# A change to a kernel

A Trainium2 kernel in raw Bass. Each change is traced through the code before it is run; then its result is given, and at the end why.

## The inputs

The reference program's inputs, by name, type and shape:

~~~text
x: float32 [6250, 64]
src: int32 [206250]
dst: int32 [206250]
edge_attr_48: float32 [206250, 48]
edge_type_3: int32 [206250]
L0_gnn_u: float32 [1, 16]
L0_gnn_W1: float32 [112, 256]
L0_gnn_b1: float32 [256]
L0_gnn_W2: float32 [256, 64]
L0_gnn_b2: float32 [64]
L1_gnn_W: float32 [128, 64]
L1_gnn_b: float32 [64]
L2_gnn_W_att: float32 [64, 512]
L2_gnn_att_src: float32 [8, 64]
L2_gnn_att_dst: float32 [8, 64]
L2_gnn_bias_att: float32 [64]
L2_gnn_W1: float32 [64, 128]
L2_gnn_b1: float32 [128]
L2_gnn_W2: float32 [128, 64]
L2_gnn_b2: float32 [64]
L2_gnn_ln1_g: float32 [64]
L2_gnn_ln1_b: float32 [64]
L2_gnn_ln2_g: float32 [64]
L2_gnn_ln2_b: float32 [64]
L3_gnn_W_rel: float32 [3, 64, 64]
L3_gnn_W_self: float32 [64, 64]
L3_gnn_b_self: float32 [64]
~~~

## The kernel

This version passes the check below. Parts that the changes do not touch are left out, as marked.

~~~python
import concourse.bass as bass
from concourse import mybir
from contextlib import ExitStack
f32, i32, bf16 = mybir.dt.float32, mybir.dt.int32, mybir.dt.bfloat16
ALU = mybir.AluOpType
ACT = mybir.ActivationFunctionType
X = mybir.AxisListType.X
P = 128
D = 64
FE = 48
HEADS = 8
HD = HEADS * D
HALF = 26
NACC = 4
JB = 7
# ... lines 16 to 34 left out
ZB = 10
LN_EPS = 1e-5
def rows_of(n):
    a = n // 16 * 16
    return [(0, a), (a, n)] if a < n else [(0, n)]
class Chain:
    KINDS = ("c", "hw", "sw") + tuple(f"side{n}{t}" for n in range(4) for t in ("", "hw"))
# ... lines 42 to 45 left out
    def prepare(self):
        used = {s[2] for s in self.steps} | ({"c", "pace"} if self.loops else set())
        self.sem = {k: self.ctx.enter_context(self.nc.semaphore(f"{self.name}_{k}")) for k in sorted(used)}
# ... lines 49 to 54 left out
    def add(self, engine, fn, kind="c", n=1, join=False):
        self.steps.append((engine, fn, kind, n, join))
    def beside(self, engine, fn, dma=0, lane=0, join=False):
        assert not self.loops
        self.steps.append((engine, fn, f"side{lane}hw" if dma else f"side{lane}", dma or 1, join))
    def run(self, engine, eng):
        run_lanes([self], engine, eng)
    def emit(self, engine, eng, i):
        total, count = self.total(), dict.fromkeys(self.KINDS, 0)
        count["c"] = 1 if self.loops else 0
        before = "c"
        for n_step, (e, fn, kind, n, join) in enumerate(self.steps):
            if e == engine:
# ... lines 68 to 74 left out
                lanes = range(4) if join is True else join or (kind[4:5] if kind.startswith("side") else ())
# ... lines 76 to 108 left out
def build(nc, x, src, dst, edge_attr, edge_type, w0a, b0a, w0b, b0b, w1, b1, watt, att_s, att_d, batt, wf1, bf1, wf2,
          bf2, g1, be1, g2, be2, w3, b3, out):
    N, E = x.shape[0], src.shape[0]
    T = -(-E // (P * 2 * HALF)) * 2 * HALF
    EP = P * T
    J = -(-(N + 1) // (P * JB)) * JB
    NP = P * J
    HI = NP // P
    TF = E // P
    REST = E - TF * P
    DUMP = NP
    TAILE = E - (P - 1) * T
    PN, TAILN = N // J, N - N // J * J
    NB = NP // BD
# ... lines 123 to 125 left out
    TW = -(-T // P)
    TU = -(-T // QUAD)
# ... lines 128 to 130 left out
    KW4 = -(-(EP // P + NP // BN) // P)
# ... lines 132 to 134 left out
    assert TF == T - 1 and 0 < REST < P and 0 < TAILE <= T and HI <= P and PN == P - 1 and 0 < TAILN < J
    def dram(name, shape, dt=f32):
        return nc.dram_tensor(name, shape, dt).ap()
    acc_d = [dram(f"acc{k}", [NP + P, D]) for k in range(NACC)]
    h1_d = dram("h1_table", [NP, D])
    srcp_d = dram("src_padded", [EP + P], i32)
    dstp_d = dram("dst_padded", [EP + P], i32)
    srct_d = dram("src_by_column", [(T + HALF) * P])
    hx_d = dram("att_row_table", [NP, ROW])
    asd_d = dram("att_logit_table", [NP, 2 * HEADS])
    y3_d = dram("relation_table", [3 * NP, D])
    run_d = dram("running_sums", [EP, D])
    attout_d = dram("att_out_table", [NP, D])
# ... lines 148 to 151 left out
    cnt_d = dram("degree", [NP])
    end_d = dram("segment_end", [NP])
    quad_d = dram("quad_sums", [KP4, BN * D])
    keep_d = dram("quad_keep", [KP4])
    row_d = dram("quad_row_of_node", [NP])
    def per_node(t):
        return t.rearrange("(p j) f -> p j f", j=J)
    def per_edge(t):
        return t[0:EP, :].rearrange("(p t) f -> p t f", t=T)
    top = ExitStack()
    with top:
        def sb(name, shape, dt=f32, ctx=top):
            return ctx.enter_context(nc.sbuf_tensor(name, shape, dt))
        def sem(name, into=None):
            if into is None:
                return top.enter_context(nc.semaphore(name))
            into.append(nc.alloc_semaphore(name))
# ... lines 169 to 173 left out
        ps = [banks[:, b, :] for b in range(8)]
# ... lines 175 to 178 left out
        src_i = sb("src_i", [P, T], i32)
        same = sb("same_dst", [P, T])
        ident = sb("ident", [P, P])
        iota = sb("iota_row", [P, P])
        part_no = sb("partition_number", [P, 1])
        linkf = sb("link_dst", [P, 1])
# ... lines 185 to 194 left out
        def normalise(ch, dst_t, src_t, tmp, relu=True, gain=None, shift=None):
# ... lines 196 to 198 left out
            ch.add(V, lambda e, i: e.tensor_reduce(st[:, :], src_t[:, :, :], X, ALU.add))
            ch.add(V, lambda e, i: e.tensor_scalar(st[:, :], st[:, :], 1.0 / D, None, ALU.mult))
            ch.add(V, lambda e, i: e.tensor_tensor(dst_t[:, :, :], src_t[:, :, :], bc(s3, full), ALU.subtract))
            ch.add(V, lambda e, i: e.tensor_tensor(tmp[:, :, :], dst_t[:, :, :], dst_t[:, :, :], ALU.mult))
            ch.add(V, lambda e, i: e.tensor_reduce(st2[:, :], tmp[:, :, :], X, ALU.add))
            ch.add(V, lambda e, i: e.tensor_scalar(st2[:, :], st2[:, :], 1.0 / D, LN_EPS, ALU.mult, ALU.add))
            ch.add("scalar", lambda e, i: e.activation(st2[:, :], st2[:, :], ACT.Sqrt))
            ch.add(V, lambda e, i: e.reciprocal(st2[:, :], st2[:, :]))
            if relu:
                ch.add(V, lambda e, i: e.scalar_tensor_tensor(dst_t[:, :, :], dst_t[:, :, :], 0.0, bc(q3, full),
                                                              ALU.max, ALU.mult))
            else:
                ch.add(V, lambda e, i: e.tensor_tensor(dst_t[:, :, :], dst_t[:, :, :], bc(q3, full), ALU.mult))
            if gain is not None:
                ch.add(V, lambda e, i: e.tensor_tensor(dst_t[:, :, :], dst_t[:, :, :],
                                                       bc(gain[:, :].unsqueeze(1), full), ALU.mult))
                ch.add(V, lambda e, i: e.tensor_tensor(dst_t[:, :, :], dst_t[:, :, :],
# ... lines 216 to 230 left out
        def two_lanes(name, make):
            out = []
            for k, (lo, n) in enumerate(((0, 4), (4, JB - 4))):
                ch = chain(f"{name}{k}", J // JB)
                make(ch, k, lo, n, ps[4 * k:4 * k + 4])
                out.append(ch)
            return tuple(out)
        def transposes(src_t, width, n, bank):
            def fn(e, i):
                for j in range(n):
                    last = e.transpose(bank[0:width, j * P:(j + 1) * P], src_t[:, j, 0:width], ident[:, :])
# ... lines 242 to 248 left out
        srcs = sb("src_ints_and_floats", [P, 2 * (T + HALF)], f32, quads)
        src0, src0f = srcs[:, 0:T + HALF].bitcast(i32), srcs[:, T + HALF:2 * (T + HALF)]
        digits = sb("dst_digits", [P, 2 * T], f32, quads)
        dlo, dhi = digits[:, 0:T], digits[:, T:2 * T]
# ... lines 253 to 259 left out
        zero = sb("zero", [P, 1024], f32, l0)
        c0 = ExitStack()
        dst_i = sb("dst_i", [P, T], i32, c0)
        dtmp = sb("dst_tmp", [P, T], i32, c0)
        edge_d = sb("edge_of_runs", [P, 3], i32, c0)
        edge_f = sb("edge_of_runs_f", [P, 3], f32, c0)
        prevf = sb("prev_f", [P, 1], f32, c0)
        def load_runs(e, tile, flat):
            body = flat[0:(P - 1) * T].rearrange("(p t) -> p t", t=T)
            d = [e.dma_start(tile[a:b, :], body[a:b, :]) for a, b in rows_of(P - 1)]
            return d + [e.dma_start(tile[P - 1:P, 0:TAILE], flat[(P - 1) * T:E].unsqueeze(0))]
        def node_rows(e, tile, flat, back=False):
            body = flat[0:PN * J, :].rearrange("(p j) f -> p j f", j=J)
            pairs = [(tile[a:b, :, :], body[a:b, :, :]) for a, b in rows_of(PN)]
            pairs.append((tile[PN:PN + 1, 0:TAILN, :], flat[PN * J:N, :].unsqueeze(0)))
            return [e.dma_start(b, a) if back else e.dma_start(a, b) for a, b in pairs]
        ch = chain("setup")
        prev_d = sb("prev_d", [P, 1], i32, c0)
        def clear_floats(e, i):
            e.memset(xs[:, :, :], 0.0)
            e.memset(ident[:, :], 0.0)
            e.memset(lower[:, :], 1.0)
            e.memset(upper[:, :], 1.0)
            return e.memset(run[1][:, :, :], 0.0)
        ch.beside("gpsimd", clear_floats, lane=2)
        def clear(e, i):
            e.memset(src_i[:, :], 0)
            e.memset(dst_i[:, :], N)
            e.memset(src0[:, :], N)
            e.memset(zero[:, :], 0.0)
            e.memset(hist[:, :], 0.0)
            e.memset(prev_d[:, :], -1)
            return e.memset(edge_d[:, :], -1)
        ch.add("vector", clear)
        def zero_table(e, flat):
            w = flat.shape[1]
# ... lines 296 to 315 stand in the diff
                    e.dma_start(srcp_d[EP:EP + P].unsqueeze(0), src_i[0:1, 0:P]),
                    e.dma_start(dstp_d[EP:EP + P].unsqueeze(1), edge_d[:, 0:1])]
        ch.beside("sync", padded_out, 4, lane=1)
        def constants(e, i):
            e.iota(iota[:, :], [[1, P]], base=0, channel_multiplier=0, allow_small_or_imprecise_dtypes=True)
            e.iota(part_no[:, :], [[0, 1]], base=0, channel_multiplier=1, allow_small_or_imprecise_dtypes=True)
            e.iota(dumprow[:, :], [[0, 1]], base=DUMP, channel_multiplier=1, allow_small_or_imprecise_dtypes=True)
            e.affine_select(out=ident[:, :], in_=ident[:, :], compare_op=ALU.not_equal, fill=1.0, base=0,
                            pattern=[[-1, P]], channel_multiplier=1)
            e.affine_select(out=lower[:, :], in_=lower[:, :], compare_op=ALU.is_gt, fill=0.0, base=0,
                            pattern=[[-1, P]], channel_multiplier=1)
            return e.affine_select(out=upper[:, :], in_=upper[:, :], compare_op=ALU.is_gt, fill=0.0, base=0,
                                   pattern=[[1, P]], channel_multiplier=-1)
        ch.beside("gpsimd", constants, lane=2)
        V = "vector"
        def same_a(e, i):
            e.tensor_tensor(same[:, 1:T], dst_i[:, 1:T], dst_i[:, 0:T - 1], ALU.is_equal)
            e.tensor_tensor(same[:, 0:1], dst_i[:, 0:1], prev_d[:, :], ALU.is_equal)
            e.tensor_copy(edge_f[:, :], edge_d[:, :])
            e.tensor_copy(src0f[:, :], src0[:, :])
            return e.tensor_scalar(dtmp[:, :], dst_i[:, :], P - 1, None, ALU.bitwise_and)
        ch.add(V, same_a)
        ch.add(V, lambda e, i: e.tensor_copy(dlo[:, :], dtmp[:, :]))
        ch.add(V, lambda e, i: e.tensor_scalar(dtmp[:, :], dst_i[:, :], 7, None, ALU.logical_shift_right))
        ch.add(V, lambda e, i: e.tensor_copy(dhi[:, :], dtmp[:, :]))
# ... lines 341 to 347 stand in the diff
        NG = len(GROUPS)
        assert NG % 2 and 2 * HS % NACC == 0
        W0 = FE + 1
        ZA = -(-J // ZB)
        ZW = [min(ZB, J - a * ZB) * W0 for a in range(ZA)]
        HAT = ps[ZA - 1][:, 448:448 + HI]
        assert ZW[-1] <= 448 and ZA == 5
        nd = ExitStack()
        both = sb("both", [P, J, D + FE], f32, nd)
        part = sb("part", [P, J, D], f32, nd)
        cum = sb("cum", [P, P], f32, nd)
        before = sb("before", [P, 1], f32, nd)
        endf = sb("end_f", [P, J], f32, nd)
        cntz = sb("counted_on_pe", [P, J], f32, nd)
        hist_t = sb("hist_by_column", [P, HI], f32, nd)
        degf = sb("deg_f", [P, J], f32, nd)
        endtile_i = sb("tiles_through_i", [P, HEADS], i32, nd)
        block1 = sb("blocks_through", [P, HEADS], f32, nd)
        NC4 = P // BN
        cnt4 = sb("quad_edges", [P, NC4], f32, nd)
        num4_i = sb("quad_pieces_i", [P, NC4], i32, nd)
        num4 = sb("quad_pieces", [P, NC4], f32, nd)
        pad4 = sb("quad_padding", [P, NC4], f32, nd)
# ... lines 371 to 385 left out
        def z_out(e, i):
            for a in range(ZA):
# ... lines 388 to 394 left out
        tail0.add("tensor", lambda e, i: e.transpose(ps[5][0:HI, 0:P], hist_t[:, :], ident[:, :]))
# ... lines 396 to 402 left out
        tail0.add("sync", lambda e, i: [e.dma_start(end_d.rearrange("(a b) -> a b", b=P), cum[0:HI, :]),
                                        e.dma_start(cnt_d.rearrange("(a b) -> a b", b=P), hist[0:HI, :])], "hw", 2)
        tail0.add("sync", lambda e, i: [e.dma_start(endf[:, :], end_d.rearrange("(p j) -> p j", j=J)),
                                        e.dma_start(degf[:, :], cnt_d.rearrange("(p j) -> p j", j=J))], "hw", 2)
# ... lines 407 to 485 left out
        def quad_turn(e, i):
            for n in range(2):
                last = e.transpose(ps[5][:, n * KW4:(n + 1) * KW4], cum4[0:KW4, n, :], ident[0:KW4, 0:KW4])
# ... lines 489 to 498 left out
        tail0.add("sync", lambda e, i: [e.dma_start(row_d.rearrange("(a b) -> a b", b=P), node4[0:HI, :]),
                                        e.dma_start(keep_d.rearrange("(a b) -> a b", b=P), keep4[0:KW4, :])], "hw", 2)
        tail0.add("sync", lambda e, i: e.dma_start(row4_f[:, :], row_d.rearrange("(p j) -> p j", j=J)), "hw")
        tail0.add(V, lambda e, i: e.tensor_scalar(row4_i[:, :], row4_f[:, :], -float(BN), None, ALU.add))
        tail0.prepare()
        with ExitStack() as ctx:
# ... lines 505 to 514 left out
            dig = [sb(f"src_digits{h}", [P, NZ, ZA + 1], f32, ctx) for h in range(2)]
# ... lines 516 to 521 left out
            TT = -(-(T + HALF) // P)
            LOOPS = T // (2 * HALF)
# ... lines 524 to 531 left out
            place0 = [borrow(0, ZA * P, bf16).rearrange("p (a c) -> p a c", c=P) for k in range(2)]
# ... lines 533 to 535 left out
            digs = borrow(1, (HH + 1) * NZ * (ZA + 1))
            dig_v = digs[:, 0:HH * NZ * (ZA + 1)].rearrange("p (h r c) -> p h r c", r=NZ, c=ZA + 1)
            dig_i = borrow(1, HH * NZ, i32).rearrange("p (h r) -> p h r", r=NZ)
            dig_p, dig_j, dig_a = (borrow(1, HH * NZ).rearrange("p (h r) -> p h r", r=NZ) for n in range(3))
            src_z = src0f[:, 0:T].rearrange("p (h r) -> p h r", r=HALF)[:, :, HS:HALF]
# ... lines 541 to 546 left out
            s_add = [sem(f"l0_acc{k}") for k in range(NACC)]
            s_init, s_tail, s_pack = sem("l0_init"), sem("l0_tail"), sem("l0_packed")
            s_away, s_gap = sem("l0_digits_negated"), sem("l0_digit_distances")
            s_srow = [sem(f"l0_src_rows_loaded{h}") for h in range(2)]
            s_turn, s_turnc, s_turnst = (sem(f"l0_{n}") for n in ("src_turned", "src_turned_copied", "src_turned_stored"))
            assert TT * P >= T + HALF > (TT - 1) * P and 12 < TT < 17 and TT * P <= HS * P
            def turned_tiles(b):
                return range(4 * b, min(4 * b + 4, TT))
            def width(c):
                return min(P, T + HALF - c * P)
            attr_v = edge_attr[0:P * TF, :].rearrange("(p t) f -> p t f", t=TF)
            with nc.Block() as block:
                @block.sync
                def _(e):
                    def load(i, h, last=False):
                        e.wait_ge(s_pack, i * 2 + h + 1)
                        t0 = (i * 2 + h) * HALF
                        if last:
                            e.dma_start(attr[h][:, HALF - 1, :], zero[:, 0:FE]).then_inc(s_tail, 16)
                            e.wait_ge(s_tail, 16)
                            e.dma_start(attr[h][0:REST, HALF - 1, :], edge_attr[P * TF:E, :]).then_inc(s_tail, 16)
                            e.wait_ge(s_tail, 32)
                            e.dma_start(attr[h][:, 0:HALF - 1, :], attr_v[:, t0:TF, :]).then_inc(s_attr[h], 16)
                        else:
                            e.dma_start(attr[h][:, :, :], attr_v[:, bass.ds(t0, HALF), :]).then_inc(s_attr[h], 16)
                    def load_rows(i, h):
                        hh = i * 2 + h
# ... lines 574 to 586 stand in the diff
                    with e.Fori(0, LOOPS - 2) as i:
                        for h in range(2):
                            load(i + 1, h)
                            load_rows(i + 1, h)
                    load(LOOPS - 1, 0)
                    load_rows(LOOPS - 1, 0)
                    load(LOOPS - 1, 1, last=True)
                    load_rows(LOOPS - 1, 1)
                    load_rows(LOOPS, 0)
                    tail0.run("sync", e)
                @block.tensor
                def _(e):
# ... lines 599 to 607 stand in the diff
                        for c in turned_tiles(b):
# ... lines 609 to 614 stand in the diff
                        last.then_inc(s_hist, 1)
                    with e.Fori(0, LOOPS) as i:
                        for h in range(2):
                            hh = i * 2 + h
                            e.wait_ge(s_stage, hh + 1)
                            def sums(k):
                                lo, hi = GROUPS[k]
                                e.wait_ge(s_eq, hh * NG + k + 3)
                                e.wait_ge(s_val, hh * NG + k + 2)
                                if k == 0:
                                    e.wait_ge(s_pack, hh + 3)
                                for r in range(lo, hi):
                                    o = ps[6][:, (r - lo) * D:(r - lo + 1) * D]
                                    same_src = eq[(h + k) % 2][:, r - lo, :]
                                    last = e.matmul(o[:, 0:FE + 1], same_src, pack[h][:, r, :], start=True, stop=True)
                                last.then_inc(s_sum, 1)
                            def z_add(m):
                                e.wait_ge(s_spread, hh * NZ + m + 2)
                                for a in range(ZA):
                                    for n in range(SPLITS):
                                        last = e.matmul(ps[a][:, 0:ZW[a]], place0[(h * NZ + m) % 2][:, a, :],
                                                        spread0[(h * NZ + m) % 2][n].rearrange("p b f -> p (b f)")[:, 0:ZW[a]],
                                                        start=False, stop=False)
# ... lines 638 to 644 left out
                            sums(NG - 1)
                            for m in range(NG - 1, NZ):
                                z_add(m)
                    e.wait_ge(s_hot, HH * NG + 1)
                    counts(1)
                    e.wait_ge(s_psrc, (HH + 2) * NG + 1)
                    for a in range(ZA):
                        last = e.matmul(ps[a][:, :], ident[:, :], zero[:, 0:512], start=False, stop=True)
                    last.then_inc(s_hist, 1)
                    tail0.run("tensor", e)
                @block.vector
                def _(e):
                    e.tensor_copy(ps[7][:, 0:P], iota[:, :])
                    e.memset(digs[:, HH * NZ * (ZA + 1):(HH + 1) * NZ * (ZA + 1)], 0.0)
                    e.memset(ohlo[1][:, :, :], 0.0)
                    e.memset(ohhi[1][:, :, :], 0.0)
                    e.memset(one[:, :], 1.0)
                    for h in range(2):
                        e.memset(val[h][:, :, FE + 1:D], 0.0)
                        last = e.memset(pack[h][:, :, FE:FE + 1], 1.0)
                    last.then_inc(s_init, 1)
                    e.sem_inc(s_eq, 2)
                    e.sem_inc(s_hot, 1)
# ... lines 668 to 673 stand in the diff
                    e.wait_ge(s_digits, 2)
                    e.tensor_copy(dig_p, dig_i).then_inc(s_digits, 1)
                    e.wait_ge(s_digits, 3)
                    e.scalar_tensor_tensor(dig_j, dig_p, -float(J), src_z, ALU.mult, ALU.add).then_inc(s_digits, 1)
                    e.wait_ge(s_digits, 4)
                    e.tensor_scalar(dig_i, dig_j, 6554.0, None, ALU.mult).then_inc(s_digits, 1)
                    e.wait_ge(s_digits, 5)
                    e.tensor_scalar(dig_i, dig_i, 16, None, ALU.logical_shift_right).then_inc(s_digits, 1)
                    e.wait_ge(s_digits, 6)
                    e.tensor_copy(dig_a, dig_i).then_inc(s_digits, 1)
                    e.tensor_scalar(dig_p, dig_p, 1.0, None, ALU.add).then_inc(s_digits, 1)
                    e.wait_ge(s_digits, 8)
                    for a in range(ZA):
                        e.scalar_tensor_tensor(dig_v[:, :, :, a], dig_a, float(a), dig_p, ALU.is_equal, ALU.mult)
                    e.scalar_tensor_tensor(dig_v[:, :, :, ZA], dig_a, -float(ZB), dig_j, ALU.mult, ALU.add)\
                     .then_inc(s_digits, 1)
                    e.wait_ge(s_digits, 9)
                    e.tensor_scalar(dig_v[:, :, :, 0:ZA].rearrange("p h r c -> p (h r) c"),
                                    dig_v[:, :, :, 0:ZA].rearrange("p h r c -> p (h r) c"), -1.0, None, ALU.add)\
                     .then_inc(s_digits, 1)
                    def rest_one(hh, h):
                        e.wait_ge(s_high, 2 * hh + 1)
                        e.wait_ge(s_spread, hh * NZ + 1)
# ... lines 697 to 701 left out
                    def spread(hh, h, m):
# ... lines 703 to 707 left out
                        e.tensor_tensor(place0[b], bc(ps[7][:, 0:P].unsqueeze(1), [P, ZA, P]),
                                        bc(dig[h][:, m, 0:ZA].unsqueeze(2), [P, ZA, P]), ALU.is_equal)
                        for n, t in enumerate((pack[h][:, HS + m, :], left0[0][:, m, :], left0[1][:, m, :])):
                            last = e.scalar_tensor_tensor(spread0[b][n], bc(ps[7][:, 0:ZB].unsqueeze(2), [P, ZB, W0]),
                                                          dig[h][:, m, ZA:ZA + 1], bc(t.unsqueeze(1), [P, ZB, W0]),
# ... lines 713 to 727 left out
                                                           accum_out=dups[h][:, r:r + 1])
                                e.tensor_tensor(eq[m][:, 0:n, :], ps[5][:, 0:n * P].rearrange("p (r j) -> p r j", j=P),
                                                bc(sfs[h][:, lo:hi].unsqueeze(2), [P, n, P]), ALU.is_equal)\
                                 .then_inc(s_eq, 1)
                                if k == 0:
                                    rest_two(hh, h)
                                if k < NG - 1:
                                    spread(hh, h, k)
                            e.wait_ge(s_eq, (hh + 1) * NG + 2)
                            e.tensor_scalar(dups[h][:, :], dups[h][:, :], 0.0, None, ALU.is_equal).then_inc(s_dup, 1)
                            e.wait_ge(s_dup, hh * 3 + 1)
                            e.scalar_tensor_tensor(tgt[:, :], sfs[h][:, :], dumprow[:, 0:1], dups[h][:, :],
                                                   ALU.subtract, ALU.mult).then_inc(s_dup, 1)
                            e.wait_ge(s_dup, hh * 3 + 2)
                            e.tensor_scalar(tgt[:, :], tgt[:, :], dumprow[:, 0:1], None, ALU.add).then_inc(s_dup, 1)
                            e.wait_ge(s_dup, hh * 3 + 3)
                            e.wait_ge(s_vfree, hh + 1)
                            e.tensor_copy(idx[h][:, 0:HS], tgt[:, :]).then_inc(s_tgt, 1)
                            for m in range(NG - 1, NZ):
                                spread(hh, h, m)
                    e.wait_ge(s_hist, 2 * LOOPS + 3)
                    e.wait_ge(s_z, HH * NZ + 2)
                    e.wait_ge(s_dig, HH + 1)
# ... lines 751 to 759 stand in the diff
                        for c in turned_tiles(b):
# ... lines 761 to 766 stand in the diff
                        for n, t in enumerate((dlo, dhi)):
                            last = e.activation(away[n][:, :], t[:, bass.ds(hh * HALF, HALF)], ACT.Copy, scale=-1.0)
                        last.then_inc(s_away, 1)
                    def hots(hh, h, k):
                        a, b = HOTG[k]
                        if k == 0:
                            e.wait_ge(s_away, hh + 1)
                            e.wait_ge(s_hist, hh + 1)
                        e.wait_ge(s_hot, hh * NG + k + 1)
                        for n, w in enumerate((P, HI)):
                            for r in range(a, b):
                                last = e.activation(gap[n][:, r - a, :], iota[:, 0:w], ACT.Square, bias=away[n][:, r:r + 1])
                        last.then_inc(s_gap, 1)
                        e.wait_ge(s_gap, hh * NG + k + 1)
                        e.activation(ohlo[h][:, a:b, :], gap[0][:, 0:b - a, :], ACT.Relu, bias=one[:, 0:1], scale=-1.0)
                        e.activation(ohhi[h][:, a:b, :], gap[1][:, 0:b - a, :], ACT.Relu, bias=one[:, 0:1], scale=-1.0)\
                         .then_inc(s_hot, 1)
                    def rows(i, h, k):
                        lo, hi = GROUPS[k]
                        if k == 0:
                            e.wait_ge(s_srow[h], (i + 1) * 16)
                        e.wait_ge(s_eq, (i * 2 + h) * NG + k + 2)
                        e.copy(ps[5][:, 0:(hi - lo) * P], srow[h][:, lo * P:hi * P]).then_inc(s_psrc, 1)
                    def digits_of(hh, h):
                        e.wait_ge(s_spread, hh * NZ + 1)
                        e.copy(dig[1 - h][:, :, :], digs[:, bass.ds((hh + 1) * NZ * (ZA + 1), NZ * (ZA + 1))]
                               .rearrange("p (r c) -> p r c", c=ZA + 1)).then_inc(s_dig, 1)
                    e.wait_ge(s_digits, 10)
                    e.copy(dig[0][:, :, :], digs[:, 0:NZ * (ZA + 1)].rearrange("p (r c) -> p r c", c=ZA + 1)).then_inc(s_dig, 1)
                    rows(0, 0, 0)
                    with e.Fori(0, LOOPS) as i:
                        for h in range(2):
# ... lines 799 to 802 left out
                            e.copy(pack[h][:, :, 0:FE], attr[h][:, :, :]).then_inc(s_pack, 1)
                            e.wait_ge(s_pack, hh + 3)
                            e.wait_ge(s_left, 2 * hh + 1)
                            e.copy(high0[0], pack[h][:, HS:HALF, :]).then_inc(s_high, 1)
                            e.wait_ge(s_left, 2 * hh + 3)
                            e.copy(high0[1], left0[0]).then_inc(s_high, 1)
                            e.wait_ge(s_vfree, hh + 1)
                            for k, (lo, hi) in enumerate(GROUPS):
                                n = hi - lo
                                if k < NG - 1:
                                    rows(i, h, k + 1)
                                else:
                                    rows(i + h, 1 - h, 0)
                                e.wait_ge(s_sum, hh * NG + k + 1 + 2 * NG + 1)
                                e.copy(val[h][:, lo:hi, 0:FE + 1],
                                       ps[6][:, 0:n * D].rearrange("p (u f) -> p u f", f=D)[:, :, 0:FE + 1])\
                                 .then_inc(s_val, 1)
                                if k == 1:
                                    digits_of(hh, h)
                                if k == 0:
                                    negated(hh)
                                hots(hh, h, k)
                    tail0.run("scalar", e)
                @block.gpsimd
# ... lines 827 to 832 stand in the diff
                        for h in range(2):
                            hh = i * 2 + h
                            e.wait_ge(s_tgt, hh + 3)
                            e.wait_ge(s_val, (hh + 1) * NG + 2)
                            for r in range(HS):
                                q, k = divmod(h * HS + r, NACC)
                                e.wait_ge(s_add[k], (i * (2 * HS // NACC) + q) * 16 + 16)
                                e.sem_inc(s_acc, 1)
                                e.indirect_dma_start(acc_d[k], bass.IndirectOffsetOnAxis(ap=idx[h][:, r:r + 1], axis=0),
                                                     val[h][:, r, :], None, compute_op=ALU.add).then_inc(s_add[k], 16)
                                if r == NACC - 1:
                                    e.sem_inc(s_vfree, 1)
                    for k in range(NACC):
                        e.wait_ge(s_add[k], 16 * (LOOPS * (2 * HS // NACC) + 1))
        src_w4, dst_w4 = srcs[:, 0:KP4].bitcast(i32), digits[:, 0:KP4].bitcast(i32)
        retired4 = []
        s_win4 = [sem(f"quad_windows{w}", retired4) for w in range(KW4 // 5)]
        with ExitStack() as ctx:
            accs = [sb("agg", [P, J, D], f32, ctx), part] + [sb(f"accumulator{k}", [P, J, D], f32, ctx) for k in range(2, NACC)]
            agg = accs[0]
            w0a_s = sb("w0a", [D + FE, 256], f32, ctx)
            w0b_s = sb("w0b", [P, 2, D], f32, ctx)
            b0a_s = sb("b0a", [P, 2], f32, ctx)
# ... lines 856 to 877 left out
            with nc.Block() as block:
                @block.sync
                def _(e):
                    for c in range(NCH):
                        for k in range(NACC):
                            e.dma_start(accs[k][:, span(c), :], per_node(acc_d[k][0:NP, :])[:, span(c), :])\
# ... lines 884 to 900 left out
                def _(e):
# ... lines 902 to 915 left out
                    def means(c):
                        e.wait_ge(s_agg[c], 16 * NACC)
                        n0 = 8 * c
                        a, cn, sc = agg[:, span(c), :], cntz[:, span(c)], st[:, span(c)]
                        for k in range(1, NACC):
# ... lines 921 to 1009 left out
                def _(e):
                    e.wait_ge(s_par, 64)
                    for c in range(NCH):
                        e.wait_ge(s_b, c + 1)
                        e.wait_ge(s_z, 8 * c + 8)
                        for k, (a, b) in enumerate(PARTS):
                            if c:
                                e.wait_ge(s_ctc, 2 * (c - 1) + k + 1)
                            for j in range(a, b):
                                last = e.transpose(ps[k][0:D + FE, (j - a) * P:(j - a + 1) * P], both[:, c * JB + j, :],
                                                   ident[:, :])
# ... lines 1021 to 1041 left out
        with ExitStack() as ctx:
# ... lines 1043 to 1099 left out
            with nc.Block() as block:
# ... lines 1101 to 1137 left out
                def _(e):
# ... lines 1139 to 1141 left out
                    e.tensor_copy(fold[0:D, :], ident[0:D, 0:D]).then_inc(s_zero, 1)
                    e.tensor_copy(fold[D:P, :], ident[D:P, D:P]).then_inc(s_zero, 1)
# ... lines 1144 to 1300 left out
                def _(e):
# ... lines 1302 to 1305 left out
                    def windows_t(w):
# ... lines 1307 to 1309 left out
                        for c in range(4):
                            last = e.transpose(ps[7][:, c * P:(c + 1) * P], w_f[:, c, :], ident[:, :])
# ... lines 1312 to 1413 left out
        with ExitStack() as ctx:
# ... lines 1415 to 1463 left out
            dcol = [sb(f"node_digit_of_column{k}", [P, 4, 4, HEADS], f32, ctx) for k in range(2)]
# ... lines 1465 to 1493 left out
            def tiles_in(w):
                return max(0, min(P, T - w * P))
            with nc.Block() as block:
# ... lines 1497 to 1532 left out
                def _(e):
# ... lines 1534 to 1541 left out
                    e.iota(dcol[0][:, :, :, :], [[1, 4], [0, 4], [0, HEADS]], base=0, channel_multiplier=0,
                           allow_small_or_imprecise_dtypes=True)
                    e.iota(dcol[1][:, :, :, :], [[0, 4], [1, 4], [0, HEADS]], base=0, channel_multiplier=0,
# ... lines 1545 to 1566 left out
                def _(e):
                    for g in range(HEADS):
                        e.transpose(ps[0][:, g * HI:(g + 1) * HI], bc(pieces[0:HI, g:g + 1], [HI, P]), ident[0:HI, 0:HI])
                    for g in range(HEADS):
                        last = e.transpose(ps[1][:, g * HI:(g + 1) * HI], bc(endtile[0:HI, g:g + 1], [HI, P]),
                                           ident[0:HI, 0:HI])
                    last.then_inc(s_thru, 1)
                    for w in range(TW):
# ... lines 1575 to 1578 left out
                        e.transpose(ps[2 + w % 2][:, 0:n], src_f[w % 2][0:n, :], ident[0:n, 0:n]).then_inc(s_st, 1)
                    e.wait_ge(s_place, 3)
                    e.transpose(ps[4][0:NL, 0:P], list_f[:, :], ident[:, :]).then_inc(s_listt, 1)
                    def turn_pair(c):
# ... lines 1583 to 1586 left out
                        for k, (a, b) in enumerate(PARTS):
                            if c:
                                e.wait_ge(s_ptc, 2 * (c - 1) + k + 1)
                            for j in range(a, b):
                                last = e.transpose(ps[k][:, (j - a) * P:(j - a + 1) * P], pair[:, c * JB + j, :], ident[:, :])
# ... lines 1592 to 1603 left out
                    def turn_h(c):
# ... lines 1605 to 1607 left out
                        for k, (a, b) in enumerate(PARTS):
                            if c:
                                e.wait_ge(s_ht, 2 * (c - 1) + k + 1)
                            for j in range(a, b):
                                last = e.transpose(ps[2 + k][0:D, (j - a) * P:(j - a + 1) * P], hs[:, c * JB + j, :], ident[:, :])
# ... lines 1613 to 1632 left out
                    for w in range(KW):
# ... lines 1634 to 1638 left out
                        for d in range(2):
                            e.transpose(ps[w % 2][:, (1 + d) * P:(2 + d) * P], digit_f[w % 2][:, d, :], ident[:, :])
                        e.transpose(ps[w % 2][:, 3 * P:4 * P], bc(blk[:, w:w + 1], [P, P]), ident[:, :]).then_inc(s_wt, 1)
                    for w in range(KW):
# ... lines 1643 to 1647 left out
                        for c in range(2):
                            last = e.transpose(ps[2 + w % 2][:, c * P:(c + 1) * P],
                                               part_w[w // 4 % 2][:, c, w % 4 * P:(w % 4 + 1) * P], ident[:, :])
# ... lines 1651 to 1725 left out
                def _(e):
# ... lines 1727 to 1746 left out
                    e.tensor_scalar(tile_i[:, :], tile_f[:, :], float(T - 1), None, ALU.min).then_inc(s_cnt, 1)
# ... lines 1748 to 1774 left out
                    e.tensor_copy(identb[:, :], ident[:, :])
                    heads = hcol[:, :, :].rearrange("p d a -> p (d a)")
                    digit = [t[:, :, :, :].rearrange("p a b h -> p (a b h)") for t in dcol]
# ... lines 1778 to 1878 left out
        with ExitStack() as ctx:
# ... lines 1880 to 1921 left out
            with nc.Block() as block:
                @block.gpsimd
                def _(e):
                    for g in range(EARLY, TU):
# ... lines 1926 to 1933 left out
                        for r in range(QUAD):
                            gather_tile(e, min(g * QUAD + r, T - 1), gathered[:, g % TRING, r, :], g % TSEMS)
# ... lines 1936 to 1992 left out
                def _(e):
# ... lines 1994 to 2027 left out
                    def turn_exps(i, u):
# ... lines 2029 to 2031 left out
                        for r in range(QUAD):
                            last = e.transpose(ps[3 + r // GROUP][:, r % GROUP * P:(r % GROUP + 1) * P],
                                               exp[u % 2][:, r, :], ident[:, :])
# ... lines 2035 to 2180 left out
        with ExitStack() as ctx:
# ... lines 2182 to 2190 left out
            typ = sb("edge_type", [P, T], i32, ctx)
# ... lines 2192 to 2197 left out
            N_TYP = 1 + 16 * (len(rows_of(P - 1)) + 1)
            with nc.Block() as block:
# ... lines 2200 to 2225 left out
                def _(e):
# ... lines 2227 to 2270 left out
                    e.scalar_tensor_tensor(src_i[:, :], typ[:, :], float(NP), src_i[:, :], ALU.mult, ALU.add)
# ... lines 2272 to 2296 left out
                def _(e):
                    for v in range(NU):
                        e.wait_ge(s_add, v + 1)
                        for d in range(UD):
                            if v:
                                e.wait_ge(s_tc, UD * (v - 1) + d + 1)
                            for hp in range(HEADS // 2):
                                a = d * HEADS + 2 * hp
                                last = e.transpose(ps[d][:, hp * BP:(hp + 1) * BP],
                                                   scaled[v % 2][0:BP, a:a + 2, :].rearrange("p a f -> p (a f)"),
                                                   ident[0:BP, 0:BP])
# ... lines 2308 to 2321 left out
        with ExitStack() as ctx:
# ... lines 2323 to 2353 left out
            with nc.Block() as block:
                @block.sync
                def _(e):
# ... lines 2357 to 2360 left out
                    for c in range(NCH):
                        e.wait_ge(s_ev, 2 * NR * (c + 1))
                        for r in range(3):
                            e.dma_start(per_node(y3_d[r * NP:(r + 1) * NP, :])[:, span(c), :], rel[c % 2][:, r, :, :])\
# ... lines 2365 to 2530 left out
                def _(e):
                    def turn_x1(c):
                        e.wait_ge(s_x1, c + 1)
                        for k, (a, b) in enumerate(PARTS):
# ... lines 2535 to 2538 left out
                            for j in range(a, b):
                                last = e.transpose(ps[k][0:D, (j - a) * P:(j - a + 1) * P], x1[:, c * JB + j, :], ident[:, :])
# ... lines 2541 to 2557 left out
                    def turn_h(c):
                        e.wait_ge(s_h, c + 1)
                        for k, (a, b) in enumerate(PARTS):
# ... lines 2561 to 2563 left out
                            for j in range(a, b):
                                last = e.transpose(ps[k][0:D, (j - a) * P:(j - a + 1) * P], hs[:, c * JB + j, :], ident[:, :])
# ... lines 2566 to 2586 left out
        with ExitStack() as ctx:
            ND = 5
            NGA = HALF - ND
            LP = T // (2 * HALF)
            NDT = 2 * LP * ND
            SLOTS = HALF + 1
            NJ = J // JB
# ... lines 2594 to 2608 left out
            col = sb("dense_columns", [P, NJ], f32, ctx)
# ... lines 2610 to 2655 left out
            with nc.Block() as block:
                @block.scalar
                def _(e):
                    def stage_index(hh, h):
                        e.copy(idx[h][:, :], src_i[:, bass.ds(hh * HALF, HALF)]).then_inc(s_idx, 1)
                    def onehots(i, h, lo, hi):
# ... lines 2662 to 2666 left out
                        for q in range(lo, hi):
# ... lines 2668 to 2670 left out
                            for k in range(a, b):
                                last = e.activation(gap[:, k - a, :], rowb[h][:, :], ACT.Square, bias=col[:, k:k + 1])
# ... lines 2673 to 2718 left out
                def _(e):
# ... lines 2720 to 2727 left out
                    def load(i, h):
                        e.dma_start(rowb[h][:, :], srct_d[bass.ds(count(i, h) * ND * P, ND * P)].partition_broadcast(P))\
                         .then_inc(s_code_row[h], 16)
# ... lines 2731 to 2734 left out
                    def load_ahead(i, h):
                        e.wait_ge(s_hot, count(i, h) * NH + NH)
                        load(i + 1, h)
                    for h in range(2):
                        load(0, h)
# ... lines 2740 to 2754 left out
                def _(e):
# ... lines 2756 to 2760 left out
                    def digits():
# ... lines 2762 to 2765 left out
                        e.tensor_scalar(typ, row, NP - 0.5, None, ALU.is_gt)
                        e.tensor_scalar(p, row, 2 * NP - 0.5, None, ALU.is_gt).then_inc(s_dig, 1)
# ... lines 2768 to 2770 left out
                        e.scalar_tensor_tensor(row, typ, -float(NP), row, ALU.mult, ALU.add).then_inc(s_dig, 1)
# ... lines 2772 to 2789 left out
                        for k in range(NJ):
                            e.tensor_scalar(col[:, k:k + 1], part_no[:, :], -1.0, -float(k * P), ALU.mult, ALU.add)\
# ... lines 2792 to 2812 left out
                    def link_and_bias():
                        e.tensor_scalar(link[:, :, :], link[:, :, :], linkf[:, 0:1], None, ALU.is_equal)
# ... lines 2815 to 2884 left out
                def _(e):
# ... lines 2886 to 2888 left out
                    for a, b in CB:
                        last = e.transpose(ps[4][0:b - a, a:a + P], dig[:, 4, a:b], ident[:, :])
# ... lines 2891 to 2905 left out
                    def turn_rows(i, h, k):
# ... lines 2907 to 2909 left out
                        for m in range(lo, hi):
                            last = e.matmul(bank_t(k)[:, (m - lo) * P:(m - lo + 1) * P], hrow[:, m, :], ident[:, :], start=True,
# ... lines 2912 to 2942 left out
        with ExitStack() as ctx:
# ... lines 2944 to 2951 left out
            with nc.Block() as block:
# ... lines 2953 to 2980 left out
                def _(e):
                    body = out[0:PN * J, :].rearrange("(p j) f -> p j f", j=J)
                    stores = 0
                    for c in range(NCH):
                        e.wait_ge(s_done, c + 1)
                        for a, b in rows_of(PN):
# ... lines 2987 to 2989 left out
                        if lo < hi:
                            e.dma_start(out[PN * J + lo:PN * J + hi, :].unsqueeze(0), res[PN:PN + 1, lo:hi, :]).then_inc(s_out, 16)
# ... lines 2992 to 2996 left out
def kernel(**inputs):
# ... lines 2998 to 3003 left out
    given = {
        "x": g["x"], "src": g["src"], "dst": g["dst"], "edge_attr": g["edge_attr_48"], "edge_type": g["edge_type_3"],
        "w0a": g["L0_gnn_W1"], "b0a": g["L0_gnn_b1"].reshape(2, 128).T, "w0b": g["L0_gnn_W2"], "b0b": g["L0_gnn_b2"],
# ... lines 3007 to 3011 left out
        "w3": _np.concatenate([w_rel[0].T, w_rel[1].T, w_rel[2].T, g["L3_gnn_W_self"].T], axis=1),
# ... lines 3013 to 3015 left out
    for name, a in given.items():
        a = _np.ascontiguousarray(a)
        arrays[f"in_{name}"] = a
        args.append(nc.dram_tensor(f"in_{name}", a.shape, mybir.dt.from_np(a.dtype), kind="ExternalInput").ap())
    args.append(nc.dram_tensor("out", g["x"].shape, f32, kind="ExternalOutput").ap())
# ... lines 3021 to 3023 left out
~~~

## The check

Each version is built for the chip and then run in the instruction-level simulator with its race detector on. The run must end, and the outputs must be finite and agree with the reference within bounds. A version can fail by a data race, a semaphore race, a deadlock, NaN or inf, wrong values, a read of memory that it has not written, or a refusal by the build. The simulator fills memory that was never written with NaN and refuses most reads of bytes that still belong to an earlier tile.

## Change 1, to the kernel above

~~~diff
--- before.py
+++ after.py
@@ -296,20 +296,22 @@
             return [e.dma_start(flat[:, c:min(c + 1024, w)], zero[:, 0:min(1024, w - c)]) for c in range(0, w, 1024)]
         def zero_accumulators(e, i):
             return sum((zero_table(e, acc_d[k].rearrange("(p a) f -> p (a f)", p=P)) for k in range(NACC)), [])
-        ch.beside("scalar", zero_accumulators, NACC * -(-((NP + P) * D // P) // 1024))
         def loads(e, i):
             a = node_rows(e, xs, x) + load_runs(e, src_i, src) + load_runs(e, dst_i, dst)
             a.append(e.dma_start(src0[:, 0:TF], src[0:P * TF].rearrange("(p t) -> p t", t=TF)))
-            col = src.unsqueeze(1)
+            runs = dst[0:(P - 1) * T].rearrange("(p t) -> p t", t=T)
+            col, dcol = src.unsqueeze(1), dst.unsqueeze(1)
             with nc.allow_non_contiguous_dma(reason="one column of indices"):
                 a.append(e.dma_start(src0[0:REST, TF:T], col[P * TF:E, :]))
+                a.append(e.dma_start(edge_d[0:P - 1, 1:2], runs[:, T - 1:T]))
+                a.append(e.dma_start(prev_d[1:P, :], runs[:, T - 1:T]))
+                a.append(e.dma_start(edge_d[0:P - 2, 2:3], runs[1:P - 1, 0:1]))
+                a.append(e.dma_start(edge_d[P - 2:P - 1, 2:3], dcol[(P - 1) * T:(P - 1) * T + 1, :]))
             return a
-        n_loads = len(rows_of(PN)) + 1 + 2 * (len(rows_of(P - 1)) + 1) + 2
+        n_loads = len(rows_of(PN)) + 1 + 2 * (len(rows_of(P - 1)) + 1) + 6
         ch.add("sync", loads, "hw", n_loads, join=(2,))
-        def edges_in(e, i):
-            return [e.dma_start(edge_d[:, 1:2], dst_i[:, T - 1:T]), e.dma_start(edge_d[0:P - 1, 2:3], dst_i[1:P, 0:1]),
-                    e.dma_start(prev_d[1:P, :], dst_i[0:P - 1, T - 1:T])]
-        ch.add("sync", edges_in, "hw", 3)
+        n_zeroed = NACC * -(-((NP + P) * D // P) // 1024)
+        ch.beside("scalar", zero_accumulators, n_zeroed)
         def padded_out(e, i):
             return [e.dma_start(srcp_d[0:EP].rearrange("(p t) -> p t", t=T), src_i[:, :]),
                     e.dma_start(dstp_d[0:EP].rearrange("(p t) -> p t", t=T), dst_i[:, :]),
@@ -341,7 +343,7 @@
         ch.add(V, lambda e, i: e.tensor_tensor(prevf[:, :], edge_f[:, 1:2], edge_f[:, 2:3], ALU.is_equal))
         ch.add(V, lambda e, i: e.scalar_tensor_tensor(linkf[:, :], edge_f[:, 1:2], 1.0, prevf[:, :], ALU.add,
                                                       ALU.mult))
-        ch.add(V, lambda e, i: e.tensor_scalar(linkf[:, :], linkf[:, :], -1.0, None, ALU.add), join=True)
+        ch.add(V, lambda e, i: e.tensor_scalar(linkf[:, :], linkf[:, :], -1.0, None, ALU.add), join=(2,))
         stage(ch)
         c0.close()
         GROUPS = [(r, min(r + 4, HS)) for r in range(0, HS, 4)]
@@ -574,13 +576,14 @@
                         e.wait_ge(s_psrc, hh * NG + NG)
                         e.dma_start(srow[h][:, :], srct_d[bass.ds(hh * HALF * P, HS * P)].partition_broadcast(P))\
                          .then_inc(s_srow[h], 16)
-                    load(0, 0)
-                    load(0, 1)
                     for b in range(-(-TT // 4)):
                         e.wait_ge(s_turnc, b + 1)
                         for c in turned_tiles(b):
                             e.dma_start(srct_d[c * P * P:(c * P + width(c)) * P].rearrange("(t p) -> t p", p=P),
                                         srow[1][0:width(c), c * P:(c + 1) * P]).then_inc(s_turnst, 16)
+                    e.wait_ge(ch.sem["side1hw"], 16 * 4)
+                    load(0, 0)
+                    load(0, 1)
                     e.wait_ge(s_turnst, 16 * TT)
                     load_rows(0, 0)
                     load_rows(0, 1)
@@ -599,9 +602,6 @@
                     e.sem_inc(s_sum, 2 * NG + 1)
                     e.sem_inc(s_z, 2)
                     e.sem_inc(s_hist, 1)
-                    e.wait_ge(s_init, 1)
-                    for a in range(ZA):
-                        e.matmul(ps[a][:, :], ident[:, :], zero[:, 0:512], start=True, stop=False)
                     for b in range(-(-TT // 4)):
                         if b > 1:
                             e.wait_ge(s_turnc, b - 1)
@@ -609,6 +609,9 @@
                             last = e.transpose(ps[5 + b % 2][0:width(c), c % 4 * P:(c % 4 + 1) * P],
                                                src0f[:, c * P:c * P + width(c)], ident[:, :])
                         last.then_inc(s_turn, 1)
+                    e.wait_ge(s_init, 1)
+                    for a in range(ZA):
+                        e.matmul(ps[a][:, :], ident[:, :], zero[:, 0:512], start=True, stop=False)
                     def counts(h):
                         for r in range(HALF):
                             last = e.matmul(HAT, ohlo[h][:, r, :], ohhi[h][:, r, :], start=False, stop=False)
@@ -668,6 +671,7 @@
                     e.sem_inc(s_left, 2)
                     e.sem_inc(s_spread, 1)
                     e.wait_ge(s_init, 1)
+                    e.wait_ge(ch.sem["side1hw"], 16 * 4)
                     e.tensor_scalar(dig_i, src_z, 21400.0, None, ALU.mult).then_inc(s_digits, 1)
                     e.wait_ge(s_digits, 1)
                     e.tensor_scalar(dig_i, dig_i, 20, None, ALU.logical_shift_right).then_inc(s_digits, 1)
@@ -751,9 +755,7 @@
                     tail0.run("vector", e)
                 @block.scalar
                 def _(e):
-                    e.wait_ge(s_init, 1)
                     e.sem_inc(s_val, 2)
-                    e.sem_inc(s_pack, 2)
                     e.copy(sfs[0][:, :], src0f[:, 0:HS]).then_inc(s_stage, 1)
                     for b in range(-(-TT // 4)):
                         e.wait_ge(s_turn, b + 1)
@@ -761,6 +763,8 @@
                             last = e.copy(srow[1][0:width(c), c * P:(c + 1) * P],
                                           ps[5 + b % 2][0:width(c), c % 4 * P:(c % 4 + 1) * P])
                         last.then_inc(s_turnc, 1)
+                    e.wait_ge(s_init, 1)
+                    e.sem_inc(s_pack, 2)
                     e.sem_inc(s_psrc, 2 * NG)
                     def negated(hh):
                         e.wait_ge(s_hot, hh * NG + 1)
@@ -827,6 +831,7 @@
                 def _(e):
                     e.sem_inc(s_vfree, 1)
                     e.sem_inc(s_tgt, 2)
+                    e.wait_ge(ch.sem["side0hw"], 16 * n_zeroed)
                     for k in range(NACC):
                         e.dma_start(acc_d[k][0:1, :], zero[0:1, 0:D]).then_inc(s_add[k], 16)
                     with e.Fori(0, LOOPS) as i:
~~~

### Trace

1. Hunks in order.
 - Hunk 1: `zero_accumulators` moves after `loads`. `edges_in` is removed, and `edge_d` and `prev_d` are now filled from DRAM `dst`. `n_loads` ends in 6. `n_zeroed` is named.
 - Hunk 2: the last setup step has `join=(2,)` instead of `join=True`.
 - Hunk 3: on sync, the first attr loads move behind the `srct_d` stores and a wait on `side1hw`.
 - Hunks 4 and 5: on tensor, the zeroing matmuls on banks 0 to 4 move behind the transposes into banks 5 and 6.
 - Hunk 6: vector waits for `side1hw` before `dig_i`.
 - Hunks 7 and 8: scalar takes `s_init` and the `s_pack` credit after the turned copies.
 - Hunk 9: gpsimd waits for `side0hw` before touching `acc_d`.

2. Shapes and indices of the new loads. `runs` is [127, T].
 - `edge_d[0:P - 1, 1:2]` and `prev_d[1:P, :]` each take 127 rows of column T-1, which is what 127 partitions need.
 - `edge_d[0:P - 2, 2:3]` takes `runs[1:P - 1, 0:1]`, 126 rows, so partition p gets dst[(p+1)T].
 - Partition 126 gets `dcol[(P - 1) * T]`, in bounds because `0 < TAILE`.
 - All four are int32 to int32 inside the non-contiguous allowance.
 - The count is two `src0` loads plus four, matching 6, so the step's increments match its wait.

3. Does partition 127 change value? Formerly `edge_d[127, 1]` held `dst_i[127, T-1]`; now it keeps the memset -1. Column 2 of that partition is -1 in both versions.
 - Old: the columns differ, `prevf` = 0, `linkf` = (d+1)*0 - 1 = -1.
 - New: -1 equals -1, `prevf` = 1, `linkf` = (-1+1)*1 - 1 = -1.
 - The results are identical. `dstp_d[EP:EP + P]` reads only column 0, still -1. `prev_d[0]` also stays -1.

4. Are the new writes ordered after the memsets? `clear` is the vector step ahead of `loads` in the chain, and its last instruction is the memset of `edge_d`, with `prev_d` just before it. The vector queue is strict FIFO per the Trainium skill's PSUM page, but issue order is not the point here: the same step already guards `dst_i` and `src0`, and the `prev_d` memset precedes the instruction that carries the step's completion. A held overlap would need an earlier memset to finish after a later one on this in-order datapath. `same_a` is a later main step and reads `edge_d`, `prev_d` and `dst_i` after the full count of `loads`.

5. Which work now outlives setup? Lane 2 is joined, so `ident`, `lower`, `upper` and `iota` are done. Lanes 0 and 1 are not.
 - Lane 0 writes `acc_d` from `zero`.
 - Lane 1 reads `src_i`, `dst_i` and `edge_d` and writes `srcp_d` and `dstp_d`.
 - `c0.close()` then frees `dst_i` and `edge_d` while lane 1 may still read them.

6. Lane 0 count: `(NP + P) * D // P` is (J+1)*64. The factor 21400/2^20 is about 1/49, which fits J = 49, giving width 3200, four pieces per table, 16 in all. The range in `zero_table` gives 0, 1024, 2048, 3072: four too. Gpsimd's `16 * n_zeroed` = 256 is the full total, so it cannot be met early. The gpsimd writes of `acc_d` come behind it, and the later block reads `acc_d` after gpsimd has waited for `s_add`. `zero` is only read in the printed block. This closes.

7. Lane 1 count: `padded_out` lists four DMAs and is added with 4, so 64 is the full total. Sync waits for it inside the block, so the later blocks' reads of the padded tables come after it.

8. Can something overwrite `dst_i` or `edge_d` before lane 1 ends? The first tile after `c0.close()` is `both`, 49*112*4 = 21952 bytes per partition. `12 < TT < 17` puts T above 1510; taking 1560, `dst_i` occupies bytes 0 to 6240, `dtmp` 6240 to 12480, `edge_d` just past that. The whole of c0, about 12.5 KB, fits under `both` if the freed space is taken in order. Everything in `ctx` lies further on.
 - The vector writes of `dig_i`, `dig_p`, `dig_v`, `place0` and `spread0` come after `e.wait_ge(ch.sem["side1hw"], 16 * 4)`.
 - Scalar writes of `dig`, `high0` and `away` come after `s_digits` reaches 10, hence after that wait.
 - Attr loads follow sync's own wait.

9. One borrowed write precedes the vector wait: `e.memset(digs[:, HH * NZ * (ZA + 1):...], 0.0)`. Does it land on `dst_i` or `edge_d`? The body of `borrow` is left out. With HH = 60 and ZA + 1 = 6, the tail starts at 60*NZ*6*4 bytes into `digs`: 8640 for NZ = 6, or 11520 for NZ = 8. If `digs` begins at the start of `both`, that is inside `dtmp`, which only vector used and setup has finished with. If `digs` lies in `part`, it is past c0 altogether. Neither placement touches lane 1's sources. The other early memsets (`ohlo`, `ohhi`, `one`, `val`, `pack`) and scalar's early `sfs[0]` and `srow[1]` show no printed overlap with c0.

10. Tensor reorder. The transposes read `src0f` and `ident`, both finished in setup, and write banks 5 and 6; vector writes bank 7. None needs `s_init`. The zeroing matmuls keep `start=True` on banks 0 to 4 and still precede `counts` and `z_add` on the same in-order engine. `HAT` lies in bank 4 and is zeroed by the same matmul. No group's bits are cleared late.

11. Scalar reorder. `s_val` gets its 2 before `s_init`. Could `sums(0)` read `pack` too early? It also waits for `s_pack` at `hh + 3`, which needs the two credits, now after `s_init`, plus one real copy. Gpsimd's read of `val` needs `s_tgt` from vector, after the memsets. This closes.

12. Deadlock trial. Sync first waits for `s_turnc` 1, raised by scalar after `s_turn` 1, raised by tensor with no wait for b = 0 and 1. For b = 2, tensor waits `s_turnc` 1; b = 3 waits 2. None of these needs an attr load. Scalar then takes `s_init` from vector and grants `s_pack` 2; sync's `load(0, 0)` and `load(0, 1)` pass at 1 and 2. Sync stores all TT blocks and waits for all before `load_rows(0, 1)` overwrites `srow[1]`. Vector's wait for `side1hw` depends only on DMAs issued in setup. No cycle forms.

13. Do `ch.sem` entries survive `stage(ch)`? `prepare` enters them in `self.ctx`; which stack that is, and whether `stage` clears anything, is in omitted lines. Nothing printed shows them released. The names `side0hw` and `side1hw` match the kinds that `beside` forms.

14. Weighing. Values agree, counts are full totals, and each unjoined lane has a wait in front of its consumers. The riskiest access is the reuse of the `dst_i` bytes while `padded_out` runs, closed by vector's wait on `side1hw`. The remaining doubt is the unseen placement of borrowed tiles and the unseen life of the chain's semaphores. The forecast is a pass.

Verdict before the run: it passes the check (chance of passing: 81 in 100).

### Result

The version passed the check. It also gave the right result on a Trainium2 chip.

## Why change 1 passed

A near version failed with a data race:

~~~text
RaceCondition: Single-core race (core 0)
WRITE(both) without proper synchronization with prior op READ(dst_i) that updates setup_side1hw to 32, but this WRITE only waited on setup_side1hw >= 0. The prior op is SDMA packets on HWDGE queue of SP (qSPDynamicHW) engines 0,1,2,3,4,5,6,7,8,9,10,11,12,13,14,15 (#16 on engine 0).
Prior Instruction I-71 :  SP DMACopy out=[dt.int32@dst_padded_set:[[1612, 128], [1, 1612]]] in=[dt.int32@dst_i_set:[[1612, 128], [1, 1612]]] queue=qSPDynamicHW mode=Copy oob_is_err=True cce_op=AluOpType.bypass single_packet=False ant_dge_precooked=True  update:S[setup_side1hw]+=16
[cut]
~~~

From that version to this one:

~~~diff
--- before.py
+++ after.py
@@ -582,4 +582,5 @@
                             e.dma_start(srct_d[c * P * P:(c * P + width(c)) * P].rearrange("(t p) -> t p", p=P),
                                         srow[1][0:width(c), c * P:(c + 1) * P]).then_inc(s_turnst, 16)
+                    e.wait_ge(ch.sem["side1hw"], 16 * 4)
                     load(0, 0)
                     load(0, 1)
@@ -587,5 +588,4 @@
                     load_rows(0, 0)
                     load_rows(0, 1)
-                    e.wait_ge(ch.sem["side1hw"], 16 * 4)
                     with e.Fori(0, LOOPS - 2) as i:
                         for h in range(2):
@@ -672,4 +672,5 @@
                     e.sem_inc(s_spread, 1)
                     e.wait_ge(s_init, 1)
+                    e.wait_ge(ch.sem["side1hw"], 16 * 4)
                     e.tensor_scalar(dig_i, src_z, 21400.0, None, ALU.mult).then_inc(s_digits, 1)
                     e.wait_ge(s_digits, 1)
~~~

The easiest place to break is the reuse of setup's freed tiles. The last setup step now has `join=(2,)`, so it does not wait for `padded_out` on lane 1. `c0.close()` then gives up `dst_i` while the store to `dstp_d` may still read it. The chain of ten `s_digits` increments, from `dig_i` to `dig_v`, writes borrowed memory.

The near version's message shows the danger: a `WRITE(both)` conflicts with a `READ(dst_i)` by the sync DMA that updates `setup_side1hw`, and the write had waited only for 0. There, vector had no lane wait, and sync's stood after the first loads. The part of the message shown names no writing instruction. It may be one of vector's borrowed writes, but the body of `borrow` is left out, and the printed lines do not exclude sync's first loads.

This version has `e.wait_ge(ch.sem["side1hw"], 16 * 4)` before `load(0, 0)` on sync and before the first `dig_i` write on vector. `padded_out` issues four DMAs, so 64 is the full total. The Trainium skill's DMA page supplies the rule: only the full count means that all the data has landed. Scalar's `dig` copy follows through `s_digits` 10. In the kernel before the change, `join=True` on the last setup step protected the same bytes.

The trace in hindsight. Steps 7 and 8 decided it: the full lane count, and the wait of vector in front of its writes into the reused bytes. Step 8's "taking 1560" is wrong: the message gives T = 1612, so `dst_i` is 6448 bytes, `dtmp` is 6448 too, and the tiles of c0 come to 12928 bytes, not "about 12.5 KB". Step 9's "HH = 60" follows that error; 31 loops of two halves give 62, so the tail starts 8928 or 11904 bytes into `digs`, still inside `dtmp` on its assumed placement. Steps 8 and 9 guessed at where tiles lie, and step 13 at the semaphores' life. The pass settles in the simulator that no early write raced and that the lane semaphores remained usable; the chip run gave the right result.

To carry over. When a join is narrowed so that DMAs outlive the tiles they read, check that each engine has a wait for their full count, its own or through another engine, before its first write into the reused bytes.
